# A change to a kernel

A Trainium2 kernel in raw Bass. Each change is traced through the code before it is run; then its result is given, and at the end why.

## The inputs

From the reference program:

~~~python
kernel_name = 'mk_hybrid_d1_jaxref_r8_2f8aec'
~~~

The reference program's inputs, by name, type and shape:

~~~text
L0_attn_a_x: float32 [16, 512, 128]
L0_attn_a_ln_gamma: float32 [128]
L0_attn_a_ln_beta: float32 [128]
L0_attn_a_W_qkv: float32 [128, 384]
L0_attn_a_b_qkv: float32 [384]
L0_attn_a_W_proj: float32 [128, 128]
L0_attn_a_b_proj: float32 [128]
L0_attn_b_Wq: float32 [128, 128]
L0_attn_b_Wk: float32 [128, 128]
L0_attn_b_Wv: float32 [128, 128]
L0_attn_b_Wo: float32 [128, 128]
L0_ffn_macro_w: float32 [128, 4]
L0_ffn_micro_w: float32 [4, 128, 2]
L0_ffn_gate_w: float32 [8, 128, 256]
L0_ffn_up_w: float32 [8, 128, 256]
L0_ffn_down_w: float32 [8, 256, 128]
~~~

## The kernel

This version passes the check below. Parts that the changes do not touch are left out, as marked.

~~~python
from contextlib import ExitStack
import concourse.bass as bass
from concourse import mybir
P = 128
NB, SEQ, D = 16, 512, 128
HEADS, HD = 16, 8
TPB = SEQ // P
NT = NB * TPB
HG = 4
NG = NB * HEADS // HG
VW = P // HG
EXPERTS, FF, RG = 8, 256, 4
# ... lines 13 to 19 left out
REPEATS = [3, 2, 1]
MROW = 64
# ... lines 22 to 31 left out
def wait(eng, sem, value):
    if not isinstance(value, int) or value > 0:
        eng.wait_ge(sem, value)
# ... lines 35 to 53 left out
class Phase:
# ... lines 55 to 61 left out
    def __exit__(self, *a):
        if self.blocks:
            self.blocks.pop().__exit__(*a)
            if self.used and a[0] is None:
                with self.nc.Block() as clear:
                    @clear.sync
                    def _(sp):
                        for sem in self.used:
                            sp.sem_clear(sem)
        return self.ctx.__exit__(*a)
    def sb(self, name, shape, dt):
        return self.ctx.enter_context(self.nc.sbuf_tensor(f"{self.name}_{name}", shape, dt))
    def ps(self, name, shape, dt=F32):
        return self.ctx.enter_context(self.nc.psum_tensor(f"{self.name}_{name}", shape, dt))
    def sem(self, name):
        self.used.append(self.ctx.enter_context(self.nc.semaphore(f"{self.name}_{name}")))
        return self.used[-1]
    def software_sems(self, n):
        return [self.own_sems.pop() for _ in range(n)]
    def sems(self, name, n):
        return [self.sem(f"{name}{i}") for i in range(n)]
    def block(self):
        self.blocks.append(self.nc.Block())
        return self.blocks[-1].__enter__()
def load_constants(nc, name, loads):
    with Phase(nc, name) as ph:
        landed = ph.sem("landed")
        block = ph.block()
        @block.sync
        def _(sp):
            for dst, src in loads:
                sp.dma_start(dst, src).then_inc(landed, 16)
            sp.wait_ge(landed, 16 * len(loads))
def finish_stats(nc, name, stats, mean, rstd, twice):
    with Phase(nc, name) as ph:
        tmp = ph.sb("tmp", [P, NT], F32)
        var = ph.sb("var", [P, NT], F32)
        inner = ph.sb("inner", [P, 2, NT], F32)
        dve_step, var_ready, std_ready = ph.sem("dve_step"), ph.sem("var_ready"), ph.sem("std_ready")
        block = ph.block()
        @block.vector
        def _(dve):
            dve.tensor_tensor(tmp[:], stats[:, :, 1], stats[:, :, 4], ALU.subtract)
            dve.tensor_tensor(var[:], stats[:, :, 2], stats[:, :, 5], ALU.add)
            dve.tensor_tensor(mean[:], stats[:, :, 1], stats[:, :, 4], ALU.add).then_inc(dve_step, 1)
            dve.wait_ge(dve_step, 1)
            dve.tensor_tensor(tmp[:], tmp[:], tmp[:], ALU.mult)
            dve.tensor_scalar(var[:], var[:], 1.0 / D, None, ALU.mult)
            dve.tensor_scalar(mean[:], mean[:], 0.5, None, ALU.mult).then_inc(dve_step, 1)
            dve.wait_ge(dve_step, 2)
            dve.scalar_tensor_tensor(inner[:, 0], tmp[:], 0.25, var[:], ALU.mult, ALU.add).then_inc(dve_step, 1)
            dve.wait_ge(dve_step, 3)
            dve.tensor_scalar(var[:], inner[:, 0], EPS_LN, None, ALU.add).then_inc(var_ready, 1)
            dve.wait_ge(std_ready, 1)
            dve.reciprocal(rstd[:], tmp[:]).then_inc(dve_step, 1)
            if twice:
                dve.wait_ge(dve_step, 4)
                dve.tensor_tensor(inner[:, 1], rstd[:], rstd[:], ALU.mult).then_inc(dve_step, 1)
                dve.wait_ge(dve_step, 5)
                dve.tensor_tensor(inner[:, 0], inner[:, 0], inner[:, 1], ALU.mult).then_inc(dve_step, 1)
                dve.wait_ge(dve_step, 6)
                dve.tensor_scalar(var[:], inner[:, 0], EPS_LN, None, ALU.add).then_inc(var_ready, 1)
                dve.wait_ge(std_ready, 2)
                dve.reciprocal(inner[:, 1], tmp[:]).then_inc(dve_step, 1)
                dve.wait_ge(dve_step, 7)
                dve.tensor_tensor(rstd[:], rstd[:], inner[:, 1], ALU.mult)
        @block.scalar
        def _(act):
            for n in range(2 if twice else 1):
                act.wait_ge(var_ready, n + 1)
                act.activation(tmp[:], var[:], ACT.Sqrt).then_inc(std_ready, 1)
def project(nc, name, src, mean, rstd, w, scratch, identity, special):
    q_parts, k_parts, v_strips = scratch
    with Phase(nc, name) as ph:
        xn = ph.sb("xn", [P, 2, TPB, D], F32)
        xT = ph.sb("xT", [P, 2, SEQ], F32)
        parts = ph.sb("parts", [P, 2, 2, 3, KEYS], BF16)
        x_special = ph.sb("x_special", [P, 2, P], F32)
        rest = ph.sb("rest", [P, 2, 2, SEQ], F32)
        VT = TPB + 1 if special else TPB
        KW = KEYS if special else SEQ
        strips = ph.sb("strips", [P, 2, VT, HEADS, VW], F32)
        scaled = ph.sb("scaled", [P, P + 1], F32)
        p_xT = ph.ps("p_xT", [P, 2, SEQ])
        p_qk = ph.ps("p_qk", [P, 2, 2, SEQ])
        p_v = ph.ps("p_v", [P, 2, SEQ])
        setup = ph.sem("setup")
        xn_ready, xT_done, xT_ready = (ph.sems(n, 2) for n in ("xn_ready", "xT_done", "xT_ready"))
        qk_ready, v_ready = ph.sems("qk_ready", 2), ph.sems("v_ready", 2)
        hi_ready, rest_ready = ph.sems("hi_ready", 2), ph.sems("rest_ready", 2)
# ... lines 152 to 157 stand in the diff
        def _(dve):
            dve.memset(strips[:], 1.0)
            if special:
                dve.memset(x_special[:], 0.0)
                for u in range(2):
                    dve.memset(parts[:, u, 1, :, SEQ:KEYS], 0.0)
            dve.tensor_scalar(scaled[:, 0:P], w["q"][:], SCALE, None, ALU.mult)
            dve.tensor_scalar(scaled[:, P:P + 1], w["bq"][:], SCALE, None, ALU.mult).then_inc(setup, 1)
            dve.wait_ge(setup, 1)
            def front(i, u):
                b = 2 * i + u
                wait(dve, xT_done[u], i)
                for t in range(TPB):
                    tile = TPB * b + t
                    last = dve.tensor_scalar(xn[:, u, t, :], src[:, tile, :], mean[:, bass.ds(tile, 1)],
                                             rstd[:, bass.ds(tile, 1)], ALU.subtract, ALU.mult)
                last.then_inc(xn_ready[u], 1)
            def back(i, u):
                wait(dve, stored[u], 16 * n_stores * i)
                for z in range(2):
                    bias = scaled[:, P:P + 1] if z == 0 else w["bk"][:]
                    dve.wait_ge(hi_ready[u], 2 * i + z + 1)
                    wait(dve, lo_ready[u], 2 * i)
                    dve.scalar_tensor_tensor(rest[:, u, z, :], p_qk[:, u, z, :], bias, parts[:, u, z, 0, 0:SEQ],
                                             ALU.add, ALU.subtract).then_inc(rest_ready[u], 1)
                    dve.wait_ge(rest_ready[u], 2 * i + z + 1)
                    dve.tensor_copy(parts[:, u, z, 1, 0:SEQ], rest[:, u, z, :]).then_inc(mid_ready[u], 1)
                dve.wait_ge(v_ready[u], i + 1)
                if special:
                    dve.tensor_tensor(strips[:, u, TPB, :, 0:HD],
                                      p_xT[:, u, 0:P].rearrange("p (h d) -> p h d", h=HEADS),
                                      w["bv"][:].rearrange("p (h d) -> p h d", h=HEADS), ALU.add)
                dve.tensor_tensor(strips[:, u, 0:TPB, :, 0:HD],
                                  p_v[:, u, :].rearrange("p (t h d) -> p t h d", t=TPB, h=HEADS),
                                  w["bv"][:].rearrange("p (o h d) -> p o h d", o=1, h=HEADS)
                                  .to_broadcast([P, TPB, HEADS, HD]), ALU.add).then_inc(v_copied[u], 1)
            one_ahead(dve, front, back, NB // 2)
        @block.scalar
        def _(act):
            act.wait_ge(setup, 1)
            def front(i, u):
                act.wait_ge(xT_done[u], i + 1)
                wait(act, v_ready[u], i)
                act.activation(xT[:, u, :], p_xT[:, u, :], ACT.Identity, scale=w["gamma"][:],
                               bias=w["beta"][:]).then_inc(xT_ready[u], 1)
            def back(i, u):
                wait(act, stored[u], 16 * n_stores * i)
                for z in range(2):
                    bias = scaled[:, P:P + 1] if z == 0 else w["bk"][:]
                    act.wait_ge(qk_ready[u], 2 * i + z + 1)
                    act.activation(parts[:, u, z, 0, 0:SEQ], p_qk[:, u, z, :], ACT.Identity,
                                   bias=bias).then_inc(hi_ready[u], 1)
            one_ahead(act, front, back, NB // 2)
        @block.gpsimd
        def _(pool):
            pool.wait_ge(setup, 1)
            def step(i, u):
# ... lines 215 to 220 stand in the diff
                        last = pool.tensor_copy(x_special[:, u, c:c + n], xT[:, u, first:end:stride])
                        c += n
                    last.then_inc(x_special_ready[u], 1)
                wait(pool, stored[u], 16 * n_stores * i)
                for z in range(2):
                    pool.wait_ge(mid_ready[u], 2 * i + z + 1)
                    pool.tensor_tensor(parts[:, u, z, 2, 0:SEQ], rest[:, u, z, :], parts[:, u, z, 1, 0:SEQ],
# ... lines 228 to 233 stand in the diff
                        last = pool.tensor_copy(parts[:, u, 1, :, c:c + n], parts[:, u, 1, :, first:end:stride])
                        c += n
                    last.then_inc(k_special_ready[u], 1)
            in_turns(pool, step, NB // 2, 2)
        @block.tensor
        def _(pe):
            pe.wait_ge(setup, 1)
            def front(i, u):
                pe.wait_ge(xn_ready[u], i + 1)
                wait(pe, xT_ready[u], i)
                if special:
                    wait(pe, v_copied[u], i)
                for t in range(TPB):
                    last = pe.transpose(p_xT[:, u, t * P:(t + 1) * P], xn[:, u, t, :], identity[:])
                last.then_inc(xT_done[u], 1)
            def back(i, u):
                pe.wait_ge(xT_ready[u], i + 1)
                wait(pe, rest_ready[u], 2 * i)
                pe.matmul(p_qk[:, u, 0, :], scaled[:, 0:P], xT[:, u, :], start=True, stop=True)\
                    .then_inc(qk_ready[u], 1)
                pe.matmul(p_qk[:, u, 1, :], w["k"][:], xT[:, u, :], start=True, stop=True)\
                    .then_inc(qk_ready[u], 1)
                wait(pe, v_copied[u], i)
                if special:
                    pe.wait_ge(x_special_ready[u], i + 1)
                    pe.matmul(p_xT[:, u, 0:P], x_special[:, u, :], w["v"][:], start=True, stop=True)
                for t in range(TPB):
                    last = pe.matmul(p_v[:, u, t * P:(t + 1) * P], xT[:, u, t * P:(t + 1) * P], w["v"][:],
                                     start=True, stop=True)
                last.then_inc(v_ready[u], 1)
            one_ahead(pe, front, back, NB // 2)
        @block.sync
        def _(sp):
            q_by_seq = q_parts.rearrange("s (b g) r t -> s b (g r) t", g=HG)
            k_by_seq = k_parts.rearrange("s (b g) r t -> s b (g r) t", g=HG)
            v_by_seq = v_strips.rearrange("(b g) p t c -> b g p t c", g=HG)
# ... lines 270 to 278 stand in the diff
                for g in range(HG):
                    sp.dma_start(v_by_seq[b, g],
                                 strips[:, u, :, g * HG:(g + 1) * HG, :].rearrange("p t j c -> p t (j c)"))\
                        .then_inc(stored[u], 16)
            in_turns(sp, step, NB // 2, 2)
            for u in range(2):
                sp.wait_ge(stored[u], 16 * n_stores * (NB // 2))
def attend(nc, name, scratch, ctx_out, identity, identity_bf, masks, penalties):
    q_parts, k_parts, v_strips = scratch
    causal = masks is not None
    KW, VT = (KEYS, TPB + 1) if causal else (SEQ, TPB)
    def fixed(v):
        return causal and v >= HG // 2
    def passes(v):
        if fixed(v):
            return [[(TPB, 0, SEQ)], [(t, t * P, (t + 1) * P) for t in range(TPB)]]
        return [[(t, t * P if causal else 0, SEQ)] for t in range(TPB)]
    PASSES = [len(passes(v)) for v in range(HG)]
    with Phase(nc, name) as ph:
        NBUF, NP = 4, 8
# ... lines 299 to 305 stand in the diff
        none = ph.sb("none", [P, HG * TPB], F32)
        max_rows = ph.sb("max_rows", [P, NBUF, P], BF16)
        probs = ph.sb("probs", [P, NP, SEQ], F32)
        ctx_sb = ph.sb("ctx_sb", [P, SEQ], F32)
        den = ph.sb("den", [P, 2, TPB, HG], F32)
        p_max = ph.ps("p_max", [P, 2, 2, SEQ])
        p_sc = ph.ps("p_sc", [P, 2, SEQ])
        p_ctx = ph.ps("p_ctx", [P, SEQ])
# ... lines 314 to 320 stand in the diff
        rows_ready, rows_copied = ph.sem("rows_ready"), ph.sem("rows_copied")
# ... lines 322 to 328 stand in the diff
            return 4 * k + c + m, (c + m) % NBUF, k + (c + m) // NBUF
        def passes_before(k, c, m=0):
            n, v, use = at(k, c, m)
            return sum(PASSES) * use + sum(PASSES[0:v])
        def pipeline(eng, step, first=-3, last=NG):
            for n in range(first, 5):
                step(n // 4, n % 4)
            with eng.Fori(1, NB - 1) as k:
                for c in range(1, 5):
                    step(k, c)
            for n in range(NG - 3, last + 1):
                step(n // 4, n % 4)
        def inside(k, c, m):
            return not isinstance(k, int) or 0 <= 4 * k + c + m < NG
        @block.vector
        def _(dve):
# ... lines 345 to 351 stand in the diff
            for v in range(NBUF):
                if causal:
                    for j in range(HG):
                        dve.tensor_copy(qs[v][MROW:P, j, :], penalties[MROW:P, v // 2, 0:SEQ])
                        last = dve.tensor_copy(ks[v][MROW:P, j, :], penalties[MROW:P, v // 2, SEQ:])
                else:
                    last = dve.memset(ks[v][MROW:MROW + 3, :, :], 1.0)
            last.then_inc(setup, 1)
            def reduce_unit(k, c, m):
                n, v, _ = at(k, c, 2)
                j, half = m // 2, m % 2
                col = TPB * j + 2 * half
                dve.wait_ge(max_scores, MAXU * n + m + 1)
                if causal and not fixed(v):
                    for r in range(2):
                        last = dve.tensor_reduce(neg_max[:, v, col + r:col + r + 1],
                                                 p_max[:, m % 2, r, 0:P * (2 * half + r + 1)], AX.X, ALU.max,
                                                 negate=True)
                else:
                    width = P + NSP if causal else SEQ
                    last = dve.tensor_reduce(neg_max[:, v, col:col + 2], p_max[:, m % 2, :, 0:width],
                                             AX.X, ALU.max, negate=True)
                last.then_inc(max_done, 1)
            def normalise(k, c):
                n, v, use = at(k, c, -1)
                turned = p_tr[:].rearrange("p (t j w) -> p t j w", t=TPB, j=HG)
                dve.wait_ge(ctx_turned, n + 1)
                dve.tensor_scalar(den[:, 0], turned[:, :, :, HD], EPS_DEN, None, ALU.max).then_inc(norm_step, 1)
                dve.wait_ge(norm_step, 2 * n + 1)
                dve.reciprocal(den[:, 1], den[:, 0]).then_inc(norm_step, 1)
                dve.wait_ge(norm_step, 2 * n + 2)
                dst = ctx_out[:].rearrange("p (b t) c -> p b t c", t=TPB)[:, use, :, v * HG * HD:(v + 1) * HG * HD]
                dve.tensor_tensor(dst.rearrange("p t (j d) -> p t j d", j=HG), turned[:, :, :, 0:HD],
                                  den[:, 1].rearrange("p t (j o) -> p t j o", o=1)
                                  .to_broadcast([P, TPB, HG, HD]), ALU.mult).then_inc(normalised, 1)
            def step(k, c):
                for m in range(MAXU):
                    if inside(k, c, 2):
                        reduce_unit(k, c, m)
                    if m == 5 and inside(k, c, -1):
                        normalise(k, c)
            pipeline(dve, step, first=-2)
        @block.gpsimd
# ... lines 395 to 400 stand in the diff
                part = [max_parts[:, v, s * HG * TPB:(s + 1) * HG * TPB] for s in range(3)]
                pool.wait_ge(max_done, MAXU * (n + 1))
                pool.tensor_tensor(part[0], neg_max[:, v, :], none[:], ALU.subtract).then_inc(split_step, 1)
                pool.wait_ge(split_step, 4 * n + 1)
                pool.tensor_tensor(max_rest[:, v, :], neg_max[:, v, :], part[0], ALU.subtract)\
                    .then_inc(split_step, 1)
                pool.wait_ge(split_step, 4 * n + 2)
                pool.tensor_tensor(part[1], max_rest[:, v, :], none[:], ALU.subtract).then_inc(split_step, 1)
# ... lines 409 to 428 stand in the diff
                wait(act, ctx_turned, n)
                act.copy(ctx_sb[:], p_ctx[:]).then_inc(ctx_copied, 1)
            def step(k, c):
                n, v, _ = at(k, c)
                before = passes_before(k, c)
                for s in range(HG * len(passes(v))):
                    if inside(k, c, 0):
                        first, end = passes(v)[s // HG][0][1], passes(v)[s // HG][-1][2]
                        act.wait_ge(scores, HG * before + s + 1)
                        if s % HG == 0:
                            wait(act, products, before + s // HG - 1)
                        act.activation(probs[:, s % NP, first:end], p_sc[:, s % 2, first:end], ACT.Exp)\
# ... lines 441 to 448 stand in the diff
        @block.tensor
        def _(pe):
            def max_unit(k, c, m):
                n, v, use = at(k, c, 2)
# ... lines 453 to 458 stand in the diff
                    bank, q = p_max[:, m % 2, r], qs[v][:, j, qt * P:(qt + 1) * P]
                    if not causal:
                        last = pe.matmul(bank[:, 0:SEQ], q, ks[v][:, j, :], start=True, stop=True)
                    elif fixed(v):
                        pe.matmul(bank[:, 0:P], q, ks[v][:, j, qt * P:(qt + 1) * P], start=True, stop=False)
                        pe.matmul(bank[:, 0:P], identity_bf[:], masks[:, 0, (2 + qt) * P:(3 + qt) * P],
                                  start=False, stop=True)
                        last = pe.matmul(bank[:, P:P + NSP], q, ks[v][:, j, SEQ:SEQ + NSP], start=True, stop=True)
                    else:
                        near = max(0, qt - 1) * P
                        pe.matmul(bank[:, 0:(qt + 1) * P], q, ks[v][:, j, 0:(qt + 1) * P], start=True, stop=False)
                        last = pe.matmul(bank[:, near:(qt + 1) * P], identity_bf[:],
                                         masks[:, 0, near - (qt - 1) * P:2 * P], start=False, stop=True)
                last.then_inc(max_scores, 1)
            def score_unit(k, c, s):
# ... lines 474 to 480 stand in the diff
                    last = pe.matmul(p_sc[:, s % 2, first:end], ks[v][:, j, kt * P:(kt + 1) * P],
                                     qs[v][:, j, first:end], start=True, stop=not masked)
                    if masked:
                        near = min(end, first + 2 * P)
                        mask = (2 + kt) * P if fixed(v) else 0
                        last = pe.matmul(p_sc[:, s % 2, first:near], identity_bf[:],
# ... lines 487 to 494 stand in the diff
                for kt, first, end in passes(v)[number]:
                    for j in range(HG):
                        last = pe.matmul(p_ctx[VW * j:VW * (j + 1), first:end], vs[v][:, kt, j, :],
                                         probs[:, (HG * number + j) % NP, first:end], start=(number == 0),
                                         stop=(number == len(passes(v)) - 1 and end == SEQ))
                last.then_inc(products, 1)
            def turn_rows(k, c):
                n, v, _ = at(k, c, 1)
                pe.wait_ge(split_step, 4 * (n + 1))
                wait(pe, normalised, n - 2)
                pe.transpose(p_tr_bf[:, 0:P], max_parts[:, v, :], identity_bf[:]).then_inc(rows_ready, 1)
            def turn_ctx(k, c):
                n, _, _ = at(k, c, -1)
                pe.wait_ge(ctx_copied, n + 1)
                wait(pe, normalised, n)
                if inside(k, c, 1):
                    pe.wait_ge(rows_copied, n + 3)
                for t in range(TPB):
                    last = pe.transpose(p_tr[:, t * P:(t + 1) * P], ctx_sb[:, t * P:(t + 1) * P], identity[:])
                last.then_inc(ctx_turned, 1)
            pe.wait_ge(setup, 2)
            def step(k, c):
                number, per_max = len(passes(c % 4)), HG * len(passes(c % 4)) // MAXU
                for s in range(HG * number):
                    if inside(k, c, 0):
                        score_unit(k, c, s)
                    if s == 4 and inside(k, c, 1):
                        turn_rows(k, c)
                    if s % per_max == per_max - 1 and inside(k, c, 2):
                        max_unit(k, c, s // per_max)
                    if s == 1 and inside(k, c, -1):
                        value_products(k, c, len(passes((c - 1) % 4)) - 1, -1)
                    if s in (6, 10, 14) and inside(k, c, 0):
                        value_products(k, c, (s - 6) // 4)
                    if s == min(8, HG * number - 2) and inside(k, c, -1):
                        turn_ctx(k, c)
# ... lines 531 to 540 stand in the diff
                    sp.dma_start(qs[v][rows, :, :].rearrange("p j t -> p (j t)"),
                                 q_parts[part:part + 1, n].rearrange("s (d j) t -> s d (j t)", d=HD)
                                 .to_broadcast([times, HD, HG * SEQ])).then_inc(loaded[v], 16)
                    sp.dma_start(ks[v][rows, :, :].rearrange("p j t -> p (j t)"),
# ... lines 545 to 557 stand in the diff
        cx = ph.sb("cx", [P, 2, TPB, D], F32)
        cT = ph.sb("cT", [P, 2, SEQ], F32)
        y = ph.sb("y", [P, 2, TPB, D], F32)
        st = ph.sb("st", [P, 2, TPB, 6], F32)
        p_cT = ph.ps("p_cT", [P, 2, SEQ])
        p_y = ph.ps("p_y", [P, 2, TPB, D])
        copied, turned, cT_ready, y_ready, biased, added, kept, counted = (
            ph.sems(n, 2) for n in ("copied", "turned", "cT_ready", "y_ready", "biased", "added", "kept", "counted"))
        x_by_seq = x[:].rearrange("p (b t) d -> p b t d", t=TPB)
        ctx_by_seq = ctx_in[:].rearrange("p (b t) d -> p b t d", t=TPB)
        block = ph.block()
        @block.tensor
        def _(pe):
            def front(i, u):
                pe.wait_ge(copied[u], i + 1)
                wait(pe, cT_ready[u], i)
                for t in range(TPB):
                    last = pe.transpose(p_cT[:, u, t * P:(t + 1) * P], cx[:, u, t, :], identity[:])
                last.then_inc(turned[u], 1)
            def back(i, u):
                pe.wait_ge(cT_ready[u], i + 1)
                wait(pe, biased[u], i)
                for t in range(TPB):
                    last = pe.matmul(p_y[:, u, t, :], cT[:, u, t * P:(t + 1) * P], w["o"][:], start=True, stop=True)
                last.then_inc(y_ready[u], 1)
            one_ahead(pe, front, back, NB // 2)
        @block.scalar
        def _(act):
            def front(i, u):
                act.wait_ge(turned[u], i + 1)
                wait(act, y_ready[u], i)
                act.copy(cT[:, u, :], p_cT[:, u, :]).then_inc(cT_ready[u], 1)
            def back(i, u):
                act.wait_ge(added[u], i + 1)
                act.copy(x_by_seq[:, 2 * i + u], y[:, u]).then_inc(kept[u], 1)
            one_ahead(act, front, back, NB // 2)
        @block.vector
        def _(dve):
            def front(i, u):
                wait(dve, turned[u], i)
                dve.tensor_copy(cx[:, u], ctx_by_seq[:, 2 * i + u]).then_inc(copied[u], 1)
            def back(i, u):
                b = 2 * i + u
                dve.wait_ge(y_ready[u], i + 1)
                wait(dve, kept[u], i)
                dve.tensor_tensor(y[:, u], p_y[:, u],
                                  w["bo"][:].rearrange("p (o d) -> p o d", o=1).to_broadcast([P, TPB, D]),
                                  ALU.add).then_inc(biased[u], 1)
                dve.wait_ge(biased[u], i + 1)
                dve.tensor_tensor(y[:, u], x_by_seq[:, b], y[:, u], ALU.add).then_inc(added[u], 1)
                dve.wait_ge(added[u], i + 1)
                wait(dve, counted[u], 2 * i)
                for t in range(TPB):
                    last = dve.bn_stats(st[:, u, t, :], y[:, u, t, :])
                last.then_inc(counted[u], 1)
                dve.wait_ge(counted[u], 2 * i + 1)
                dve.tensor_copy(stats[:].rearrange("p (b t) s -> p b t s", t=TPB)[:, b], st[:, u])\
                   .then_inc(counted[u], 1)
            one_ahead(dve, front, back, NB // 2)
def route(nc, name, x, mean, rstd, w, identity, positions, weights, slot_group):
    NS = RG + EXPERTS
    with Phase(nc, name) as ph:
        xn = ph.sb("xn", [P, 2, TPB, D], F32)
        xT = ph.sb("xT", [P, 2, SEQ], F32)
        logits = ph.sb("logits", [P, NT, NS], F32)
        sig = ph.sb("sig", [P, NT, NS], F32)
        top = ph.sb("top", [P, NT], F32)
        top_w = ph.sb("top_w", [P, 2, NT], F32)
        taken = ph.sb("taken", [P, NT], F32)
        equal = ph.sb("equal", [P, NT, RG], F32)
        onehot = ph.sb("onehot", [P, NT, RG], F32)
        onehot_bf = ph.sb("onehot_bf", [P, NT, RG], BF16)
        chosen = ph.sb("chosen", [P, NT, RG, EPG], F32)
        micro = ph.sb("micro", [P, NT, EPG], F32)
        micro_sum = ph.sb("micro_sum", [P, NT], F32)
        counts = ph.sb("counts", [P, 3, NT, RG], F32)
        padded = ph.sb("padded", [P, RG], I32)
        starts = ph.sb("starts", [P, 2, RG], F32)
        place = ph.sb("place", [P, NT, RG], F32)
        place_sum = ph.sb("place_sum", [P, NT], F32)
# ... lines 638 to 641 left out
        xn_ready, turned, xT_ready, log_ready, log_copied = (
            ph.sems(n, 2) for n in ("xn_ready", "turned", "xT_ready", "log_ready", "log_copied"))
        sig_ready, onehot_ready, rank_ready, dve_step = (
            ph.sem(n) for n in ("sig_ready", "onehot_ready", "rank_ready", "dve_step"))
# ... lines 646 to 749 left out
def scatter_rows(nc, name, x, mean, rstd, positions, weights, sorted_rows, clear):
    with Phase(nc, name) as ph:
        NR = 4
# ... lines 753 to 755 left out
        zeroed, cleared, begun = ph.sem("zeroed"), ph.sem("cleared"), ph.sem("begun")
        ready, written = ph.sems("ready", NR), ph.software_sems(NR)
        block = ph.block()
        if clear:
            @block.sync
            def _(sp):
                sp.wait_ge(zeroed, 1)
                flat = sorted_rows.rearrange("(q p s) c -> q p (s c)", q=4, p=P)
                for q in range(4):
                    sp.dma_start(flat[q], zero[:]).then_inc(cleared, 16)
# ... lines 766 to 778 left out
        def _(pool):
            if clear:
                pool.wait_ge(cleared, 16 * 4)
            def step(i, u):
                pool.wait_ge(ready[u], i + 1)
                pool.sem_inc(begun, 1)
# ... lines 785 to 789 left out
def experts(nc, name, sorted_rows, sorted_out, slot_group, w, identity):
    with Phase(nc, name) as ph:
        NR = 4
# ... lines 793 to 802 left out
        loaded, stored = ph.sems("loaded", NR), ph.software_sems(2)
        x_turned, xT_ready, gu_ready, silu_ready = (ph.sem(n) for n in ("x_turned", "xT_ready", "gu_ready", "silu_ready"))
        hidden_ready, h_turned, hT_ready, y_ready, y_copied = (
            ph.sem(n) for n in ("hidden_ready", "h_turned", "hT_ready", "y_ready", "y_copied"))
# ... lines 807 to 809 left out
        def pipeline(eng, body):
            body(0)
            with eng.Fori(1, SLOTS // NR - 1) as i:
                body(i)
            body(SLOTS // NR - 1)
        def steps(step):
            def body(i):
                for u in range(NR + 1 if isinstance(i, int) and i == SLOTS // NR - 1 else NR):
                    step(i, u)
            return body
        def first(s):
            return isinstance(s, int) and s == 0
        def last_slot(s):
            return isinstance(s, int) and s == SLOTS - 1
        def past(s):
            return isinstance(s, int) and s == SLOTS
        @block.sync
        def _(sp):
            def step(i, u):
# ... lines 829 to 831 left out
                wait(sp, hidden_ready, s - NR + 1)
                wait(sp, x_turned, s - NR + 1)
                sp.dma_start(rows[:, u, :], rows_by_slot[s]).then_inc(loaded[u], 16)
            pipeline(sp, steps(step))
        @block.scalar
        def _(act):
            def step(i, u):
                s = NR * i + u
                if not first(s):
# ... lines 841 to 847 left out
            pipeline(act, steps(step))
        @block.vector
        def _(dve):
# ... lines 851 to 854 left out
            def step(i, u):
                s = NR * i + u
                if first(s):
# ... lines 858 to 860 left out
                if not past(s):
                    dve.wait_ge(silu_ready, s + 1)
                    wait(dve, h_turned, s - 1)
                    for e in range(EPG):
                        last = dve.scalar_tensor_tensor(hidden[:, u % 2, e, :], act_g[:, u % 2, e, :],
# ... lines 866 to 868 left out
                if not first(s):
# ... lines 870 to 873 left out
            pipeline(dve, steps(step))
        @block.gpsimd
        def _(pool):
            def step(i, u):
                s = NR * i + u
                if not first(s):
                    pool.wait_ge(y_copied, s)
                    pool.dma_start(out_by_slot[s - 1], y[:, (u - 1) % 2, :]).then_inc(stored[(u - 1) % 2], 16)
            pipeline(pool, steps(step))
# ... lines 883 to 885 left out
        def _(pe):
            gu = w["gate_up"][:].rearrange("p (g e) f -> p g e f", g=RG)
            dn = w["down"][:].rearrange("p (g c) d -> p g c d", g=RG)
            def turn_x(s, v, i):
                pe.wait_ge(loaded[v], 16 * (i + 1))
# ... lines 891 to 896 left out
            def body(i):
                ends = isinstance(i, int) and i == SLOTS // NR - 1
                group = {u: pe.value_load(slot_group[0:1, bass.ds(NR * i + u, 1)], min_val=0, max_val=RG - 1)
                         for u in range(0 if first(i) else -1, NR)}
                for u in range(NR + 1 if ends else NR):
                    s = NR * i + u
                    if first(s):
# ... lines 904 to 908 left out
                    if not first(s):
# ... lines 910 to 920 left out
                    if not first(s):
# ... lines 922 to 927 left out
            pipeline(pe, body)
def gather_rows(nc, name, x, positions, sorted_out, stats):
    with Phase(nc, name) as ph:
        NR = 4
# ... lines 932 to 934 left out
        indexed, fetched, added = ph.sems("indexed", NR), ph.software_sems(NR), ph.sems("added", NR)
        counted, kept = ph.sems("counted", NR), ph.sems("kept", NR)
        begun = ph.sem("begun")
# ... lines 938 to 957 left out
        def _(pool):
            def step(i, u):
                pool.wait_ge(indexed[u], i + 1)
                wait(pool, kept[u], i)
                pool.sem_inc(begun, 1)
# ... lines 963 to 974 left out
def build(nc, a, out):
    with Phase(nc, "all") as ph:
        Phase.own_sems = [ph.sem(f"software_dma{i}") for i in range(2 * (4 + 2 + 4))]
# ... lines 978 to 980 left out
        before = ph.sb("before_f", [P, P], F32)
# ... lines 982 to 990 left out
        q_parts = nc.dram_tensor("q_parts", [3, NG, HG * HD, SEQ], BF16, kind="Internal").ap()
        sorted_rows = nc.dram_tensor("sorted_rows", [SLOTS * P, ROW], F32, kind="Internal").ap()
        sorted_out = nc.dram_tensor("sorted_out", [SLOTS * P, D], F32, kind="Internal").ap()
        scratch = [(q_parts, nc.dram_tensor(f"k_parts{z}", [3, NG, HG * HD, SEQ + z * P], BF16, kind="Internal").ap(),
                    nc.dram_tensor(f"v_strips{z}", [NG, P, TPB + z, HG * VW], F32, kind="Internal").ap())
# ... lines 996 to 1017 left out
        with Phase(nc, "load") as ld:
            x_landed, weights_landed = ld.sems("x_landed", 4), ld.sem("weights_landed")
            block = ld.block()
            @block.sync
            def _(sp):
                for q, (dst, src) in enumerate(loads[0:4]):
                    sp.dma_start(dst, src).then_inc(x_landed[q], 16)
                for dst, src in loads[4:]:
                    sp.dma_start(dst, src).then_inc(weights_landed, 16)
                sp.wait_ge(weights_landed, 16 * len(loads[4:]))
# ... lines 1028 to 1038 left out
                dve.tensor_copy(ffn["before"][:], before[:])
# ... lines 1040 to 1059 left out
        with Phase(nc, "m") as mk:
            masks = mk.sb("masks", [P, 2, (2 + TPB) * P], BF16)
            penalties = mk.sb("penalties", [P, 2, SEQ + KEYS], BF16)
            with Phase(nc, "mf") as mf:
                masks_f = mf.sb("masks_f", [P, 2, (2 + TPB) * P], F32)
                penalties_f = mf.sb("penalties_f", [P, 2, SEQ + KEYS], F32)
                masks_landed, penalties_landed = mf.sem("masks_landed"), mf.sem("penalties_landed")
                block = mf.block()
                @block.sync
                def _(sp):
                    sp.dma_start(masks_f[:], a["masks"]).then_inc(masks_landed, 16)
                    sp.dma_start(penalties_f[:], a["penalties"]).then_inc(penalties_landed, 16)
# ... lines 1072 to 1079 left out
        with Phase(nc, "out") as o:
            stored = o.sem("stored")
            block = o.block()
            @block.sync
            def _(sp):
                out_v = out.rearrange("b (t p) d -> p (b t) d", p=P)
                for q in range(4):
                    sp.dma_start(out_v[:, NT // 4 * q:NT // 4 * (q + 1), :], x[:, NT // 4 * q:NT // 4 * (q + 1), :]).then_inc(stored, 16)
                sp.wait_ge(stored, 16 * 4)
def shape_constants():
# ... lines 1090 to 1096 left out
    masks = np.zeros((P, 2, (2 + TPB) * P), np.float32)
# ... lines 1098 to 1103 left out
    penalties = np.zeros((P, 2, SEQ + KEYS), np.float32)
    penalties[MROW:MROW + 3, :, SEQ:] = 1.0
    token = np.arange(SEQ)
    row = MROW + 3
# ... lines 1108 to 1113 left out
    row = MROW + 3
# ... lines 1115 to 1156 left out
~~~

## The check

Each version is built for the chip and then run in the instruction-level simulator with its race detector on. The run must end, and the outputs must be finite and agree with the reference within bounds. A version can fail by a data race, a semaphore race, a deadlock, NaN or inf, wrong values, a read of memory that it has not written, or a refusal by the build. The simulator fills memory that was never written with NaN and refuses most reads of bytes that still belong to an earlier tile.

## Change 1, to the kernel above

~~~diff
--- before.py
+++ after.py
@@ -152,6 +152,7 @@
         mid_ready, lo_ready, v_copied = ph.sems("mid_ready", 2), ph.sems("lo_ready", 2), ph.sems("v_copied", 2)
         x_special_ready, k_special_ready = ph.sems("x_special_ready", 2), ph.sems("k_special_ready", 2)
         stored = ph.sems("stored", 2)
+        waited = ph.sem("waited")
         n_stores = 6 + HG
         block = ph.block()
         @block.vector
@@ -215,6 +216,7 @@
                 if special:
                     pool.wait_ge(xT_ready[u], i + 1)
                     wait(pool, v_ready[u], i)
+                    pool.sem_inc(waited, 1)
                     c = 0
                     for first, end, stride in SPECIAL:
                         n = len(range(first, end, stride))
@@ -228,6 +230,7 @@
                                        ALU.subtract).then_inc(lo_ready[u], 1)
                 if special:
                     pool.wait_ge(lo_ready[u], 2 * i + 2)
+                    pool.sem_inc(waited, 1)
                     c = SEQ
                     for first, end, stride in SPECIAL:
                         n = len(range(first, end, stride))
@@ -270,9 +273,10 @@
             def step(i, u):
                 b = 2 * i + u
                 for z, dst, width in ((0, q_by_seq, SEQ), (1, k_by_seq, KW)):
-                    sp.wait_ge(lo_ready[u], 2 * i + z + 1)
                     if z == 1 and special:
                         sp.wait_ge(k_special_ready[u], i + 1)
+                    else:
+                        sp.wait_ge(lo_ready[u], 2 * i + z + 1)
                     for s in range(3):
                         sp.dma_start(dst[s, b], parts[:, u, z, s, 0:width]).then_inc(stored[u], 16)
                 sp.wait_ge(v_copied[u], i + 1)
@@ -299,7 +303,6 @@
         qs = [ph.sb(f"qs{v}", [P, HG, SEQ], BF16) for v in range(NBUF)]
         ks = [ph.sb(f"ks{v}", [P, HG, KW], BF16) for v in range(NBUF)]
         vs = [ph.sb(f"vs{v}", [P, VT, HG, VW], F32) for v in range(NBUF)]
-        zeros = ph.sb("zeros", [3, HG * SEQ], BF16)
         neg_max = ph.sb("neg_max", [P, NBUF, HG * TPB], F32)
         max_rest = ph.sb("max_rest", [P, NBUF, HG * TPB], F32)
         max_parts = ph.sb("max_parts", [P, NBUF, P], BF16)
@@ -314,7 +317,8 @@
         p_tr = ph.ps("p_tr", [P, SEQ])
         p_tr_bf = p_tr[:].bitcast(BF16)
         setup = ph.sem("setup")
-        loaded = ph.sems("loaded", NBUF)
+        loaded, v_loaded = ph.sems("loaded", NBUF), ph.sems("v_loaded", NBUF)
+        rows_cleared = ph.sem("rows_cleared")
         max_landed = ph.sems("max_landed", NBUF)
         max_scores, max_done = ph.sem("max_scores"), ph.sem("max_done")
         split_step, split_done = ph.sem("split_step"), ph.sem("split_done")
@@ -322,7 +326,7 @@
         scores, exps, products = ph.sem("scores"), ph.sem("exps"), ph.sem("products")
         ctx_copied, ctx_turned, normalised = ph.sem("ctx_copied"), ph.sem("ctx_turned"), ph.sem("normalised")
         norm_step = ph.sem("norm_step")
-        LOADS = 2 * len(REPEATS) + 2
+        LOADS = 2 * len(REPEATS)
         MAXU = 2 * HG
         block = ph.block()
         def at(k, c, m=0):
@@ -345,7 +349,6 @@
             for v in range(NBUF):
                 dve.memset(qs[v][:], 0.0)
                 dve.memset(ks[v][:], 0.0)
-            dve.memset(zeros[:], 0.0)
             dve.memset(max_parts[:], 0.0)
             dve.memset(none[:], 0.0).then_inc(setup, 1)
             dve.wait_ge(setup, 1)
@@ -395,6 +398,12 @@
         def _(pool):
             pool.wait_ge(setup, 1)
             def step(k, c):
+                if inside(k, c, 3):
+                    n, v, _ = at(k, c, 3)
+                    wait(pool, split_step, 4 * (n - 1))
+                    wait(pool, scores, HG * passes_before(k, c))
+                    pool.memset(qs[v][MROW:MROW + 3, :, :], 0.0).then_inc(rows_cleared, 1)
+                    pool.wait_ge(rows_cleared, n + 1)
                 if not inside(k, c, 2):
                     return
                 n, v, _ = at(k, c, 2)
@@ -409,20 +418,13 @@
                 pool.wait_ge(split_step, 4 * n + 3)
                 pool.tensor_tensor(part[2], max_rest[:, v, :], part[1], ALU.subtract)\
                     .then_inc(split_step, 1)
-            pipeline(pool, step, first=-2)
+            pipeline(pool, step, first=-3)
         @block.scalar
         def _(act):
             def copy_rows(k, c):
                 n, v, _ = at(k, c, 1)
                 act.wait_ge(rows_ready, n + 1)
                 act.copy(max_rows[:, v, :], p_tr_bf[:, 0:P]).then_inc(rows_copied, 1)
-            def move_rows(k, c):
-                n, v, _ = at(k, c, 1)
-                act.wait_ge(rows_copied, n + 1)
-                for part in range(3):
-                    act.dma_start(qs[v][MROW + part:MROW + part + 1, :, :].rearrange("p j (t c) -> p (j t) c", c=P),
-                                 max_rows[part * HG * TPB:(part + 1) * HG * TPB, v, :])\
-                        .then_inc(max_landed[v], 16)
             def copy_ctx(k, c):
                 n, _, _ = at(k, c, -1)
                 act.wait_ge(products, passes_before(k, c))
@@ -441,8 +443,6 @@
                             .then_inc(exps, 1)
                     if s == 5 and inside(k, c, 1):
                         copy_rows(k, c)
-                    if s == 6 and inside(k, c, 1):
-                        move_rows(k, c)
                     if s == 4 and inside(k, c, -1):
                         copy_ctx(k, c)
             pipeline(act, step, first=-1)
@@ -453,6 +453,7 @@
                 j, half = m // 2, m % 2
                 if m == 0:
                     pe.wait_ge(loaded[v], 16 * LOADS * (use + 1))
+                    pe.wait_ge(rows_cleared, n + 1)
                 wait(pe, max_done, MAXU * n + m - 1)
                 for r in range(2):
                     qt = 2 * half + r
@@ -474,7 +475,7 @@
                 n, v, use = at(k, c)
                 j = s % HG
                 if s == 0:
-                    pe.wait_ge(max_landed[v], 16 * 3 * (use + 1))
+                    pe.wait_ge(max_landed[v], 16 * (use + 1))
                 wait(pe, exps, HG * passes_before(k, c) + s - 1)
                 for kt, first, end in passes(v)[s // HG]:
                     masked = causal and kt < TPB
@@ -487,8 +488,10 @@
                                          masks[:, 1, mask:mask + near - first], start=False, stop=True)
                 last.then_inc(scores, 1)
             def value_products(k, c, number, m=0):
-                n, v, _ = at(k, c, m)
+                n, v, use = at(k, c, m)
                 before = passes_before(k, c, m)
+                if number == 0:
+                    pe.wait_ge(v_loaded[v], 16 * (use + 1))
                 pe.wait_ge(exps, HG * (before + number + 1))
                 if number == 0:
                     wait(pe, ctx_copied, n)
@@ -531,10 +534,14 @@
             pipeline(pe, step, first=-2)
         @block.sync
         def _(sp):
+            def move_rows(k, c):
+                n, v, _ = at(k, c, 1)
+                sp.wait_ge(rows_copied, n + 1)
+                sp.dma_start(qs[v][MROW:MROW + 3, :, :].rearrange("p j t -> p (j t)"),
+                             max_rows[0:3 * HG * TPB, v, :]).then_inc(max_landed[v], 16)
             def load(k, c):
                 n, v, _ = at(k, c, 3)
-                if inside(k, c, -1):
-                    wait(sp, products, passes_before(k, c))
+                wait(sp, scores, HG * passes_before(k, c))
                 r = 0
                 for part, times in enumerate(REPEATS):
                     rows = slice(HD * r, HD * (r + times))
@@ -545,13 +552,18 @@
                                  k_parts[0:times, n].rearrange("s (d j) t -> s d (j t)", d=HD))\
                         .then_inc(loaded[v], 16)
                     r += times
-                sp.dma_start(qs[v][MROW:MROW + 3, :, :].rearrange("p j t -> p (j t)"), zeros[:])\
-                    .then_inc(loaded[v], 16)
-                sp.dma_start(vs[v][:].rearrange("p t j c -> p t (j c)"), v_strips[n]).then_inc(loaded[v], 16)
+            def load_values(k, c):
+                n, v, _ = at(k, c, 3)
+                wait(sp, products, passes_before(k, c))
+                sp.dma_start(vs[v][:].rearrange("p t j c -> p t (j c)"), v_strips[n]).then_inc(v_loaded[v], 16)
             sp.wait_ge(setup, 2)
             def step(k, c):
                 if inside(k, c, 3):
                     load(k, c)
+                if inside(k, c, 1):
+                    move_rows(k, c)
+                if inside(k, c, 3):
+                    load_values(k, c)
             pipeline(sp, step, first=-3)
 def attention_out(nc, name, x, ctx_in, w, identity, stats):
     with Phase(nc, name) as ph:
~~~

### Trace

1. Hunks in order.
 - project: new semaphore `waited`, with `pool.sem_inc(waited, 1)` before each of the two special-column copy groups.
 - project, SP: for z == 1 and special, `k_special_ready` replaces the `lo_ready` wait.
 - attend, SBUF: `zeros` (3 x 2048 bf16) and its DVE memset go.
 - attend, semaphores: `v_loaded` (4) and `rows_cleared` (1) are new; LOADS goes from 8 to 6.
 - attend, Pool: a memset of `qs[v][64:67]` for unit m+3, and the pipeline starts at -3.
 - attend, ACT: `move_rows` is removed.
 - attend, PE: waits on `rows_cleared`, on `max_landed` at 16 per use, and on `v_loaded`.
 - attend, SP: `move_rows` becomes one DMA; `load` waits on `scores`; `load_values` waits on `products`.

2. `waited` is incremented by Pool only and no printed line waits on it. It is in `used`, so it is cleared after the block like its neighbours. No tensor is touched. Closed.

3. Does SP still see the third part of k before storing it? Pool runs `pool.wait_ge(lo_ready[u], 2 * i + 2)` before the special copies, and the last copy increments `k_special_ready[u]`. At i = 0, `k_special_ready` = 1 implies `lo_ready` = 2. `lo_ready` follows `mid_ready`, which follows `rest_ready`, which follows `hi_ready`, so all three parts are written. For z = 0 the wait `2 * i + 1` stays. The next trip asks for 3. Ordered.

4. LOADS: REPEATS has three entries with two DMAs each, making 6 per unit, and PE waits for 96 * (use + 1). The zeros and value loads no longer increment `loaded`. The counts agree. `v_loaded` gets 16 per use and `max_landed` gets 16 per use from one DMA; both match their waits.

5. Reuse of qs/ks by SP. At step m, `load` fills unit n = m+3 in slot n % 4, whose last user is n-4 = m-1. `passes_before(k, c)` counts the passes of units 0..m-1. `score_unit` increments once per s, HG per pass, so `scores` >= HG * that count covers every score of unit m-1. The max matmuls of unit m-1 stand earlier on PE, and the Trainium skill's TensorE page says matmuls start and complete in program order. The value products read vs and probs, not qs or ks. In the prologue the value is zero or negative and `wait` skips it, with fresh slots. Sound.

6. Reuse of vs: `load_values` waits for the products of units up to m-1, the old condition. `value_products` number 0 waits `16 * (use + 1)` with use taken from `at(k, c, m)`. Sound.

7. The new move DMA: dst is `qs[v][64:67]` as [3, 2048], src is `max_rows[0:48, v, :]` as [48, 128]; both hold 6144 elements. Source row = part*16 + 4j + qt, column c. Destination = part, then j*512 + qt*128 + c. The order is the same, and each pattern steps partitions only in dim 0. Is the unequal shape refused? The passing q load already pairs [24, 2048] with [3, 8, 2048], so equal shapes are not demanded there, though the innermost sizes matched. The Trainium skill does not say more; a small doubt remains.

8. Does the move overwrite rows that max matmuls still need? `rows_copied` n+1 follows `rows_ready`, which follows `split_step` 4(n+1), then `max_done` 8(n+1), then all eight `max_scores` increments. Is `max_rows[v]` rewritten too early? ACT copies unit n+4 after PE turned its rows, long after PE waited `max_landed` for unit n. Both are ordered.

9. Deadlock check by steps.
 - Pool step -3 clears unit 0 (`rows_cleared` = 1) and returns.
 - Pool step -2 clears unit 1 (2), then waits `max_done` >= 8 for unit 0. PE step -2 needs `rows_cleared` 1 and `loaded[0]` 96; both are available.
 - Pool step -1 clears unit 2 and waits `split_step` >= 4, which its own previous step supplied.
 - SP step -1: load(2), then `move_rows` of unit 0 waits `rows_copied` 1, from ACT step -1, from PE `turn_rows` at s = 4, from Pool step -2. No cycle.
 - Middle m: PE `max_unit` for m+2 needs `rows_cleared` m+3 from Pool step m-1, which needs scores up to m-2. SP step m-1 loads m+2 on the same condition, then moves unit m after ACT step m-1. `load_values` at m-1 needs the last products of m-2, issued by PE in step m-1 at s = 1, before PE needs anything later from SP.
 - Last: unit 63 is loaded and cleared at step 60, moved at 62, scored at 63. It drains.

10. The new Pool memset against later users of rows 64..66: for unit n it waits on scores of unit n-4, which themselves waited on the previous move. PE waits `rows_cleared` n+1 before the max matmuls. The rows loaded by SP are 0..47, disjoint. A 3-partition bf16 SBUF memset starting at 64 on Pool is legal.

11. The same memset against the first writers. Who writes `qs[v][64:67]` at start-up? DVE runs `dve.memset(qs[v][:], 0.0)`, then `dve.memset(none[:], 0.0).then_inc(setup, 1)`, so setup = 1. Then for causal it runs `dve.tensor_copy(qs[v][MROW:P, j, :], penalties[MROW:P, v // 2, 0:SEQ])` over partitions 64..127, for v = 0..3 and j = 0..3. Only after that does `last.then_inc(setup, 1)` make setup = 2.

12. What does Pool wait for? `pool.wait_ge(setup, 1)`. At step -3 (k = -1, c = 1): n = 0, v = 0, `wait(pool, split_step, -4)` is skipped, and the `scores` value is negative and skipped. The memset of `qs[0][64:67]` is issued with setup >= 1 as its only condition. DVE's copies into `qs[0][64:128]` start at that same moment.

13. Could another line order them? PE and SP both wait `setup` 2, but Pool depends on neither before this memset. At step -2, n = 1: `split_step` value 0 is skipped, `scores` is skipped, and only its own `rows_cleared` stands before it, so `qs[1][64:67]` is equally open. The first path to setup = 2 is `pool.wait_ge(max_done, MAXU * (n + 1))`, after both memsets. Before the change Pool wrote nothing in qs, and the zero rows came from SP behind `sp.wait_ge(setup, 2)`. That removed order has no replacement.

14. Is the causal branch used? `load_constants`-style phase "m" builds `masks` and `penalties`, and `attend` takes both; the call lines are left out, but the phase exists only for it. In the non-causal form DVE's second stage writes ks alone, so there is no conflict there. `shape_constants` prints penalties starting their extra rows at MROW + 3, so the q half of rows 64..66 is probably zero and values would survive either order; the accesses are still two unordered writes.

15. Weighing: the dependency chains, counts and slot reuse hold. The DMA shape in step 7 is a small build doubt. The unordered Pool memset and DVE `tensor_copy` on `qs[0]` and `qs[1]`, partitions 64..66, exist on every schedule of the causal attention. The expected first failure is a data race reported there.

Verdict before the run: it fails with a data race (chance of passing: 6 in 100).

### Result

The version failed with a data race.

~~~text
RaceCondition: Single-core race (core 0)
WRITE(Ba_qs0) without proper synchronization with prior op WRITE(Ba_qs0) which is DVE instruction #2005, but this WRITE is only synchronized with DVE instructions through #2004.
Prior Instruction I-7310 : DVE TensorCopy wait:S[Ba_setup]>=1 out=[dt.bfloat16@Ba_qs0_set+131072:[[2048, 64], [1, 512]]] in=[dt.bfloat16@m_penalties_set+147456:[[2304, 64], [1, 512]]] 
Current Instruction I-7798 :  PL Memset wait:S[Ba_setup]>=1 out=[dt.bfloat16@Ba_qs0_set+131072:[[2048, 3], [1, 2048]]] mode=Const constant=0  update:S[Ba_rows_cleared]++1
~~~

## Trying a fix

Steps 11 to 13 found this fault: I-7798 is the Pool memset of `qs[0][64:67]`, behind `Ba_setup` >= 1 only, and I-7310, DVE #2005, is the `penalties` copy made after that first increment. Pool needs `setup` 2 once, which covers `qs[1]` too.

~~~diff
--- before.py
+++ after.py
@@ -397,5 +397,5 @@
         @block.gpsimd
         def _(pool):
-            pool.wait_ge(setup, 1)
+            pool.wait_ge(setup, 2)
             def step(k, c):
                 if inside(k, c, 3):
~~~

The second `setup` increment hangs on DVE's last start-up write, after every copy into `qs`, so all Pool memsets follow them. DVE reaches that increment without needing Pool, in the causal and the other form alike, so no deadlock is added. No count or space changes. The remaining risk is a later fault the race hid, such as the `move_rows` DMA with unequal shapes or a slot reuse, but those chains hold when traced. Chance of passing: 88 in 100.

The patched version passed the check.

The pass confirms that waiting for `setup` 2 cures the race: DVE's copies now precede Pool's first clearing. It also bears out the counts and the row move in simulation; the patched version was not run on a chip. Clearing of `qs[0]` now waits for the copies into all four slots, so the possible overlap with the later slots' start-up is given up. The rest of the change stays. The `qs[1]` pair was never reported by itself.

## Why change 1 failed

The rule, from the message: a write needs a synchronised order with another engine's prior write of the same bytes. In the original kernel the zeros came by SP's DMA behind `sp.wait_ge(setup, 2)`.

On a chip the engines are equally unordered. Both writes likely store 0, and the later row move is ordered behind PE's `setup` wait. Some lines that fill `penalties` are left out, so harm is unclear (not run).

The trace in hindsight. Steps 11 to 13 decided it. The `qs1` pair is derived from the code and not shown by the run. Recounted: 6 loads give 96 per use, rows 0 to 47 are loaded, the move has 6144 elements on each side, and `split_step` is asked for -4, 0 and 4 at the first three Pool steps. The build doubt in step 7 was settled by the first run, which reached the race detector; the patched version keeps that DMA and passed with right values. Steps 3 to 10 describe lines that the patched version leaves alone, and its pass agrees with them. Step 14 rests partly on left-out lines; the `m_penalties` operand of the copy confirms the causal branch.

To carry over. When a write moves to another engine, compare that engine's start-up wait with the one the old writer had. A semaphore raised in two stages orders only the initialising writes before the value waited for.
